# A change to a kernel

A Trainium2 kernel in raw Bass. Each change is traced through the code before it is run; then its result is given, and at the end why.

## The inputs

From the reference program:

~~~python
kernel_name = 'mk_xattn_seq_d4_seqx_r4_c09a52'
~~~

The reference program's inputs, by name, type and shape:

~~~text
x: float32 [8, 112, 256]
ctx_1024: float32 [8, 375, 256]
mask_Bx1xSxS2_ff0: float32 [8, 1, 112, 375]
L0_xattn_sa_ln_g: float32 [256]
L0_xattn_sa_ln_b: float32 [256]
L0_xattn_sa_in_w: float32 [768, 256]
L0_xattn_sa_in_b: float32 [768]
L0_xattn_sa_out_w: float32 [256, 256]
L0_xattn_sa_out_b: float32 [256]
L0_xattn_ca_q_ln_g: float32 [256]
L0_xattn_ca_q_ln_b: float32 [256]
L0_xattn_ca_kv_ln_g: float32 [256]
L0_xattn_ca_kv_ln_b: float32 [256]
L0_xattn_ca_in_w: float32 [768, 256]
L0_xattn_ca_in_b: float32 [768]
L0_xattn_ca_out_w: float32 [256, 256]
L0_xattn_ca_out_b: float32 [256]
L0_xattn_moe_ln_g: float32 [256]
L0_xattn_moe_ln_b: float32 [256]
L0_xattn_router_w: float32 [8, 256]
L0_xattn_router_b: float32 [8]
L0_xattn_e_fc1_w: float32 [8, 1024, 256]
L0_xattn_e_fc1_b: float32 [8, 1024]
L0_xattn_e_fc2_w: float32 [8, 256, 1024]
L0_xattn_e_fc2_b: float32 [8, 256]
L1_xattn_ln1a_g: float32 [256]
L1_xattn_ln1a_b: float32 [256]
L1_xattn_ln1b_g: float32 [256]
L1_xattn_ln1b_b: float32 [256]
L1_xattn_ln2a_g: float32 [256]
L1_xattn_ln2a_b: float32 [256]
L1_xattn_ln2b_g: float32 [256]
L1_xattn_ln2b_b: float32 [256]
L1_xattn_sa_qw: float32 [256, 256]
L1_xattn_sa_qb: float32 [256]
L1_xattn_sa_kw: float32 [256, 256]
L1_xattn_sa_kb: float32 [256]
L1_xattn_sa_vw: float32 [256, 256]
L1_xattn_sa_vb: float32 [256]
L1_xattn_sa_pw: float32 [256, 256]
L1_xattn_sa_pb: float32 [256]
L1_xattn_ca_qw: float32 [256, 256]
L1_xattn_ca_qb: float32 [256]
L1_xattn_ca_kw: float32 [256, 256]
L1_xattn_ca_kb: float32 [256]
L1_xattn_ca_vw: float32 [256, 256]
L1_xattn_ca_vb: float32 [256]
L1_xattn_ca_pw: float32 [256, 256]
L1_xattn_ca_pb: float32 [256]
L1_xattn_m1_w1: float32 [256, 1024]
L1_xattn_m1_b1: float32 [1024]
L1_xattn_m1_w2: float32 [1024, 256]
L1_xattn_m1_b2: float32 [256]
L1_xattn_m2_w1: float32 [256, 1024]
L1_xattn_m2_b1: float32 [1024]
L1_xattn_m2_w2: float32 [1024, 256]
L1_xattn_m2_b2: float32 [256]
L2_xattn_s1: float32 [256]
L2_xattn_wq_c: float32 [256, 16, 64]
L2_xattn_wk_c: float32 [256, 4, 64]
L2_xattn_wv_c: float32 [256, 4, 64]
L2_xattn_wo_c: float32 [1024, 256]
L2_xattn_s2: float32 [256]
L2_xattn_w1_1: float32 [256, 2048]
L2_xattn_w2_1: float32 [1024, 256]
L2_xattn_s3: float32 [256]
L2_xattn_wq_s: float32 [256, 16, 64]
L2_xattn_wk_s: float32 [256, 4, 64]
L2_xattn_wv_s: float32 [256, 4, 64]
L2_xattn_wo_s: float32 [1024, 256]
L2_xattn_s4: float32 [256]
L2_xattn_w1_2: float32 [256, 2048]
L2_xattn_w2_2: float32 [1024, 256]
L3_xattn_ln1_w: float32 [256]
L3_xattn_ln2_w: float32 [256]
L3_xattn_Wq: float32 [256, 1024]
L3_xattn_Wk: float32 [256, 256]
L3_xattn_Wv: float32 [256, 256]
L3_xattn_Wo: float32 [1024, 256]
L3_xattn_Wgate: float32 [256, 1024]
L3_xattn_Wup: float32 [256, 1024]
L3_xattn_Wdown: float32 [1024, 256]
~~~

## The kernel

This version passes the check below. Parts that the changes do not touch are left out, as marked.

~~~python
from contextlib import ExitStack
import numpy as np
import concourse.bass as bass
from concourse import mybir
F32 = mybir.dt.float32
I32 = mybir.dt.int32
ALU = mybir.AluOpType
ACT = mybir.ActivationFunctionType
AX_X = mybir.AxisListType.X
P = 128
B, S, D = 8, 112, 256
T = 375
KC, KP = 3, 125
H, HG = 16, 4
DC = D // P
E, FF = 8, 1024
FC = FF // P
HALF = B // 2 * S
NEG = -1.0e30
class Attn:
    def __init__(self, name, dh, cross, kind, eps, norm_ctx=False, mask=None, qk=None, qkv_bias=False, out_bias=None,
                 reads_ctx=False):
        self.name, self.dh, self.cross, self.kind, self.eps = name, dh, cross, kind, eps
        self.norm_ctx, self.mask, self.qk, self.qkv_bias, self.out_bias = norm_ctx, mask, qk, qkv_bias, out_bias
        self.reads_ctx = reads_ctx
        self.nk = T if cross else S
# ... lines 27 to 35 stand in the diff
        self.nprobs = 4
# ... lines 37 to 42 stand in the diff
            self.dve = {0: ["norm"], 2: ["cnorm"]} if norm_ctx else {0: ["norm"]}
        elif dh == 16:
            self.plan = {1: ["XT"], 2: ["Q", "K0"], 3: ["V0"]}
            self.dve = {0: ["norm"], 1: ["stats"]} if reads_ctx else {0: ["norm"]}
        elif cross:
# ... lines 48 to 54 stand in the diff
                self.dve = {0: ["norm"], 2: ["cnorm"],
# ... lines 56 to 63 stand in the diff
    def in_bank(self, bank, before=None):
        end = len(self.pieces) if before is None else self.pieces.index(before)
        return sum(self.bank_of[x] == bank for x in self.pieces[:end])
class Mlp:
    def __init__(self, name, kind, eps, act, out_bias=None, experts=1):
        self.name, self.kind, self.eps, self.act, self.out_bias, self.experts = name, kind, eps, act, out_bias, experts
BLOCKS = [
# ... lines 71 to 73 left out
    Attn("L1_sa", 16, False, "ln", 1e-6, mask="causal", qkv_bias=True, out_bias=2),
# ... lines 75 to 77 left out
    Attn("L2_ca", 64, True, "rms", 1e-6, qk="norm"),
    Mlp("L2_m1", "rms", 1e-6, "swiglu"),
    Attn("L2_sa", 64, False, "rms", 1e-6, qk="norm"),
    Mlp("L2_m2", "rms", 1e-6, "swiglu"),
    Attn("L3_ca", 64, True, "rms", 1e-6, norm_ctx=True, mask="input", qk="rope"),
# ... lines 83 to 86 left out
    def __init__(self, i, o):
        self.i, self.o = i, o
    def __add__(self, k):
        return Batch(self.i, self.o + k)
def parity(m):
    return (m if isinstance(m, int) else m.o) % 2
# ... lines 93 to 110 stand in the diff
            at["qk"] += B * bool(blk.qk)
            at["ctx"] += B // 2 * (blk.cross or blk.reads_ctx)
            at["mask"] += B // 2 * (blk.mask == "input")
            at["wat"] += 1
        else:
            at["xn"] += 1
            at["out"] += B * (1 if blk.experts == 1 else blk.experts + 1)
            at["ff"] += blk.experts * 2 * FC
            at["hh"] += 4
            at["wml"] += 1
# ... lines 121 to 123 left out
def columns():
    at, n = {}, 0
    def put(name, width):
        nonlocal n
        at[name] = n
        n += width
    for blk in BLOCKS:
# ... lines 131 to 133 left out
        if isinstance(blk, Attn):
# ... lines 135 to 159 left out
def build(nc, x, ctx, mask, consts, rows, b2, rbias, attn_w, mlp_w, out):
    with ExitStack() as es:
        def sb(name, shape, dt=F32):
            return es.enter_context(nc.sbuf_tensor(name, shape, dt))
        def sem(name):
            return es.enter_context(nc.semaphore(name))
# ... lines 166 to 172 left out
        xn = sb("xn", [S, D])
        wat = sb("wat", [P, 5 * FF])
        wml = sb("wml", [P, 8 * FF + 2 * FC])
# ... lines 176 to 186 left out
        sizes = dict(qz=2 * H * S, kT=2 * DC * T, pT=4 * KC * HG * S, probs=6 * 448, ms=2 * 448, oT=8 * S,
                     cn=KC * D, hT=DC * S, cT=DC * T, qt=FF, kt=KC * D, sq=FF)
        arena = sb("arena", [P, sum(sizes.values())])
        view, a0 = {}, 0
# ... lines 191 to 193 left out
        qz = view["qz"].rearrange("p (t h s) -> p t h s", t=2, h=H)
        kT = view["kT"].rearrange("p (t c k) -> p t c k", t=2, c=DC)
        pT = view["pT"].rearrange("p (t k h s) -> p t k h s", t=4, k=KC, h=HG)
        probs = view["probs"].rearrange("p (t k) -> p t k", t=6)
        ms = view["ms"].rearrange("p (t k) -> p t k", t=2)
        oT = view["oT"].rearrange("p (c s) -> p c s", s=S)
        cn = view["cn"].rearrange("p (k d) -> p k d", k=KC)
        hT = view["hT"].rearrange("p (c s) -> p c s", c=DC)
        cT = view["cT"].rearrange("p (c k) -> p c k", c=DC)
        qt, sq = view["qt"], view["sq"]
        kt = view["kt"].rearrange("p (k d) -> p k d", k=KC)
# ... lines 205 to 217 left out
        big1 = gsc[:, 256:768].rearrange("p (b i j) -> p b i j", b=B, i=E)
        gcur = gsc[:, 224:240].rearrange("p (t b) -> p t b", t=2)
        gT = arena[0:E, g1 + 4 * HALF + 1024:g1 + 4 * HALF + 1024 + B * S]
        big2 = sb("big2", [S, 512])[:, :].rearrange("p (b i j) -> p b i j", b=B, i=E)
        gates = sb("gates", [S, E, B])
        rstd8 = sb("rstd8", [S, B])
# ... lines 224 to 231 stand in the diff
        wat_loaded = [sem("wat_loaded0"), sem("wat_loaded1")]
        wml_loaded = [sem("wml_loaded0"), sem("wml_loaded1")]
        ctx_loaded = [sem("ctx_loaded0"), sem("ctx_loaded1")]
        mask_loaded = [sem("mask_loaded0"), sem("mask_loaded1")]
# ... lines 236 to 242 stand in the diff
        qk_ready = sem("qk_ready")
        kr_ready = sem("kr_ready")
        rope_step = sem("rope_step")
        scored, masked, maxed = sem("scored"), sem("masked"), sem("maxed")
# ... lines 247 to 252 stand in the diff
        h_full, h_done = sem("h_full"), sem("h_done")
        gate_full, gate_exp, gate_ready = sem("gate_full"), sem("gate_exp"), sem("gate_ready")
        gt_full, gt_done = sem("gt_full"), sem("gt_done")
        block = es.enter_context(nc.Block())
        PREV_CROSS = {}
        last = None
        for n, blk in enumerate(BLOCKS):
            if isinstance(blk, Attn) and blk.cross:
                PREV_CROSS[n] = last
                last = n
        ATTN = [n for n, blk in enumerate(BLOCKS) if isinstance(blk, Attn)]
        MLPS = [n for n, blk in enumerate(BLOCKS) if isinstance(blk, Mlp)]
        def wat_at(n):
            return (5 * FF // 2) * (ATTN.index(n) % 2) if BLOCKS[n].dh == 16 else 0
        def attn_weights(n):
            blk, o = BLOCKS[n], wat_at(n)
            dq = blk.cq * P
            wq = wat[:, o:o + DC * dq].rearrange("p (k n) -> p k n", k=DC)
            o += DC * dq
            wk = wat[:, o:o + DC * D].rearrange("p (k n) -> p k n", k=DC)
            o += DC * D
            wv = wat[:, o:o + DC * D].rearrange("p (k n) -> p k n", k=DC)
            o += DC * D
            wo = wat[:, o:o + blk.cq * D].rearrange("p (k n) -> p k n", k=blk.cq)
# ... lines 277 to 280 left out
        def mlp_weights(n, half=None):
# ... lines 282 to 284 left out
            w1 = wml[:, o:o + DC * w1n].rearrange("p (k n) -> p k n", k=DC)
            o += DC * w1n
            w2 = wml[:, o:o + FC * D].rearrange("p (f n) -> p f n", f=FC)
# ... lines 288 to 307 left out
        def batches(eng, body):
            body(0)
            with eng.Fori(0, B // 2 - 1) as i:
                body(Batch(i, 1))
                body(Batch(i, 2))
            body(B - 1)
            body(B)
        def count(base, per, b, k=0):
            if isinstance(b, int):
                return b * per + (base + k)
            return b.i * (2 * per) + max(b.o * per + base + k, 1)
        def more(b):
            return not isinstance(b, int) or b < B - 1
        def lagged(b, s, lag, units):
            b, s = (b, s - lag) if s >= lag else (b + -1, s - lag + units)
            return None if isinstance(b, int) and not 0 <= b < B else (b, s)
# ... lines 324 to 333 left out
        def wait(eng, s, value):
            if isinstance(value, int) and value <= 0:
                return
            eng.wait_ge(s, value)
        @block.sync
        def _(sp):
            def load_attn(n):
# ... lines 341 to 345 left out
                sp.dma_start(wat[:, o:o + attn_width(blk)], attn_w[n]).then_inc(wat_loaded[i % 2], 16)
            def load_mlp(n):
# ... lines 348 to 351 left out
                sp.dma_start(wml[:, WH * half:WH * half + mlp_width(blk)], mlp_w[n]).then_inc(wml_loaded[half], 16)
            def load_context(n):
# ... lines 354 to 363 left out
                for m in range(B):
# ... lines 365 to 368 left out
                    elif m >= 2:
                        if blk.norm_ctx:
                            sp.wait_ge(cn_ready, st["cn"] + m - 1)
                        else:
                            sp.wait_ge(w_full, st["w"] + (m - 2) * np_ + blk.pieces.index("CT1") + 1)
                        if blk.mask == "input":
                            sp.wait_ge(masked, st["masked"] + (m - 1) * blk.units)
# ... lines 376 to 379 left out
            sp.dma_start(bias_rows[:, :, :], rows.partition_broadcast(P)).then_inc(loaded, 16)
            sp.dma_start(rb_row[:, :], rbias.partition_broadcast(P)).then_inc(loaded, 16)
# ... lines 382 to 404 left out
        def _(pe):
            def attention(n):
                blk, st = BLOCKS[n], START[n]
                np_, units, gu, lag = len(blk.pieces), blk.units, blk.gu, blk.lag
                wq, wk, wv, wo = attn_weights(n)
                mm = nc.tensor.matmul
                def piece(m, name, outs_before):
# ... lines 412 to 414 left out
                    wait(pe, done, value - 1)
                    if outs_before is not None and blk.bank_of[name] == 0:
                        wait(pe, out_done, outs_before)
# ... lines 418 to 421 left out
                    if name == "XT":
                        pe.wait_ge(xn_ready, count(st["xn"], 1, m, 1))
# ... lines 424 to 426 left out
                    elif name in ("CT0", "CT1"):
                        c = int(name[2])
                        if blk.norm_ctx:
                            pe.wait_ge(cn_ready, count(st["cn"], 1, m, 1))
                        else:
                            pe.wait_ge(ctx_loaded[par], half * 16 + (st["ctx"] * 16 + 16))
# ... lines 433 to 448 left out
                    elif name in ("V0", "V1", "KP0", "KP1"):
# ... lines 450 to 452 left out
                        for i, q in enumerate(chunks):
                            for k2 in range(DC):
                                last = mm(ps[0:blk.kp, W_BANK, i * D:(i + 1) * D], kv[:, k2, q * blk.kp:(q + 1) * blk.kp],
                                          w[:, k2], start=k2 == 0, stop=k2 == DC - 1)
                    elif name in ("QP0", "QP1"):
                        i = int(name[2])
                        for k2 in range(DC):
                            last = mm(ps[0:S, W_BANK, :], hT[:, k2], wq[:, k2, i * 512:(i + 1) * 512],
                                      start=k2 == 0, stop=k2 == DC - 1)
                    elif name in ("QT0", "QT1"):
                        i = int(name[2])
                        if i == 0:
                            pe.wait_ge(qk_ready, count(st["qk"], 1, m, 1))
                        for r in range(4):
                            last = nc.tensor.transpose(ps[:, W_BANK, r * S:(r + 1) * S],
                                                       qt[0:S, (4 * i + r) * P:(4 * i + r + 1) * P], ident[0:S, 0:S])
                    elif name in ("KT0", "KT1"):
                        c = int(name[2])
                        if c == 0:
                            pe.wait_ge(*((kr_ready, count(0, 1, m, 1)) if blk.qk == "rope" else (qk_ready, count(st["qk"], 1, m, 1))))
                        for q in range(blk.kc):
                            last = nc.tensor.transpose(ps[:, W_BANK, q * blk.kp:(q + 1) * blk.kp],
                                                       kt[0:blk.kp, q, c * P:(c + 1) * P], ident[0:blk.kp, 0:blk.kp])
                    last.then_inc(w_full, 1)
                def scores(b, s):
                    free = masked if blk.mask else exped
                    base = st["masked"] if blk.mask else st["unit"]
# ... lines 480 to 485 stand in the diff
                                  qz[:, parity(b), head_of(u) if blk.dh == 16 else u],
# ... lines 487 to 494 stand in the diff
                            o = (i * blk.kc + q) * S
                            last = nc.tensor.transpose(ps[0:blk.kp, T_BANK + s % 2, o:o + S],
                                                       buf[:, i * blk.nk + q * blk.kp:i * blk.nk + (q + 1) * blk.kp],
# ... lines 498 to 504 stand in the diff
                        wait_evacuated(pe, blk, st, b, [x for x in blk.pieces if x[0] == "V"])
                    if g == 3 and blk.no == 2:
                        pe.wait_ge(o_done, count(st["o"], blk.no, b, 1))
                    kp = blk.kp
                    for q in range(blk.kc):
                        if blk.dh == 16:
                            for i in range(HG):
                                c = g // 2
                                last = mm(ps[32 * i:32 * i + 32, O_BANK, c * S:(c + 1) * S], vz16[0:kp, par, q, head_of(g * HG + i)],
                                          pT[0:kp, g % 4, q, i], start=g % 2 == 0 and q == 0,
                                          stop=g % 2 == 1 and q == blk.kc - 1, skip_group_check=True)
                        else:
# ... lines 517 to 522 stand in the diff
                    k = sum(blk.bank_of[x] == 0 for x in blk.early) if more(prep + -1) else 0
                    wait(pe, w_done[0], count(st["w0"], blk.in_bank(0), prep, k))
                    for c in range(blk.cq):
                        last = mm(ps[0:S, W_BANK, 0:D], oT[:, c], wo[:, c], start=c == 0, stop=c == blk.cq - 1)
                    last.then_inc(out_full, 1)
                pe.wait_ge(wat_loaded[st["wat"] % 2], 16 * (st["wat"] // 2 + 1))
                for name in blk.pieces:
                    piece(0, name, None)
                def body(b):
# ... lines 532 to 545 stand in the diff
                batches(pe, body)
            def feed_forward(n):
                blk, st = BLOCKS[n], START[n]
                mm = nc.tensor.matmul
                glu = blk.act != "gelu"
                pe.wait_ge(xn_ready, st["xn"] + 1)
                for b2_ in range(B // 2):
                    for c in range(DC):
                        for j in range(2):
                            last = nc.tensor.transpose(ps[:, T_BANK + b2_, (c * 2 + j) * S:(c * 2 + j + 1) * S],
                                                       xnA[:, 2 * b2_ + j, c * P:(c + 1) * P], ident[0:S, 0:S])
                    last.then_inc(h_full, 1)
                pe.wait_ge(h_done, st["hh"] + 4)
                if blk.experts > 1:
                    rw = cs("rw", DC * E).rearrange("p (k e) -> p k e", k=DC)
                    for b in range(B):
                        for k2 in range(DC):
                            last = mm(ps[0:S, T_BANK, b * E:(b + 1) * E], hA[:, k2, b * S:(b + 1) * S], rw[:, k2],
# ... lines 564 to 566 left out
                    for b in range(B):
                        last = nc.tensor.transpose(ps[0:E, T_BANK + 1 + b // 4, (b % 4) * S:(b % 4 + 1) * S], gates[:, :, b],
# ... lines 569 to 576 left out
                def expert(base_f, base_o, w1, w2, e_wait):
                    e_wait()
                    nb = 4
                    for half in range(2):
                        for f in range(FC):
# ... lines 582 to 591 left out
                            else:
                                wait(pe, f_done, base_f + (t - 1))
# ... lines 594 to 611 left out
                if blk.experts == 1:
                    w1, w2, _ = mlp_weights(n)
# ... lines 614 to 616 left out
                else:
                    with pe.Fori(0, E // 2) as i:
                        for half in range(2):
                            w1, w2, _ = mlp_weights(n, half)
# ... lines 621 to 624 left out
            for n, blk in enumerate(BLOCKS):
                wait(pe, out_done, START[n]["out"])
                (attention if isinstance(blk, Attn) else feed_forward)(n)
        @block.scalar
        def _(act):
            go = nc.scalar.activation
            def attention(n):
                blk, st = BLOCKS[n], START[n]
                np_, units, lag, nk = len(blk.pieces), blk.units, blk.lag, blk.nk
                kp = blk.kp
                def piece(m, name):
# ... lines 636 to 638 left out
                    act.wait_ge(w_full, count(st["w"], np_, m, k + 1))
# ... lines 640 to 652 left out
                    elif name in ("K0", "K1"):
                        for i, c in enumerate([int(name[1])] if blk.cross else range(DC)):
                            last = go(kT[:, par, c, 0:nk], W[:, i * S:i * S + nk], ACT.Identity,
                                      bias=cs(blk.name + "_bk", DC)[:, c:c + 1])
                    elif name in ("V0", "V1"):
                        chunks = ([0, 1] if name == "V0" else [2]) if blk.cross else [0]
                        for i, q in enumerate(chunks):
                            src = W[0:kp, i * D:(i + 1) * D]
                            if blk.dh == 16:
                                dst = vz[0:kp, par, q * H * 32:(q + 1) * H * 32]
                                dst = bass.AP(tensor=dst.tensor, offset=dst.offset, ap=[list(dst.ap[0]), [64, 8], [48, 2], [1, 16]])
                                last = go(dst, src.rearrange("p (a z d) -> p a z d", z=2, d=16), ACT.Copy)
                            else:
                                last = go(vz64[0:kp, par, q], src, ACT.Copy)
                    elif name in ("QP0", "QP1"):
                        i = int(name[2])
                        last = go(qt[0:S, i * 512:(i + 1) * 512], W[0:S], ACT.Copy)
                    elif name in ("KP0", "KP1"):
                        chunks = ([0, 1] if name == "KP0" else [2]) if blk.cross else [0]
                        last = go(kt[0:kp, chunks[0]:chunks[-1] + 1], W[0:kp, 0:len(chunks) * D].rearrange("p (k d) -> p k d", d=D),
                                  ACT.Copy)
                    elif name in ("QT0", "QT1"):
                        i = int(name[2])
                        for z in range(2):
                            last = go(qz[:, par, 8 * i + 4 * z:8 * i + 4 * z + 4], W[:, 0:4 * S].rearrange("p (r s) -> p r s", s=S),
                                      ACT.Identity, scale=cs("mask64", 2)[:, z:z + 1])
                    elif name in ("KT0", "KT1"):
                        c = int(name[2])
# ... lines 681 to 688 stand in the diff
                        last = go(probs[0:S, s % blk.nprobs, i * nk:(i + 1) * nk], src[:, i * nk:(i + 1) * nk], ACT.Exp,
                                  bias=negmax[:, u:u + 1], accum_out=rowsum[:, u:u + 1])
                    last.then_inc(exped, 1)
                def evacuate(b, o):
                    act.wait_ge(av_done, count(st["group"], 4 // blk.wg, b, 4 if blk.no == 1 else o + 1))
                    if blk.dh == 16:
                        for c in range(DC):
                            last = go(oT[:, c], ps[:, O_BANK, c * S:(c + 1) * S], ACT.Identity,
                                      bias=cs(blk.name + "_bv", DC)[:, c:c + 1])
                    else:
                        last = go(oT[:, 4 * o:4 * o + 4], ps[:, O_BANK, 0:4 * S].rearrange("p (r s) -> p r s", s=S), ACT.Copy)
                    last.then_inc(o_done, 1)
                for name in blk.pieces:
                    piece(0, name)
                def body(b):
                    for s in steps(b, blk, lag + 1):
# ... lines 705 to 711 stand in the diff
                            elif blk.no == 2 and g % 2 == 1:
                                evacuate(at[0], g // 2)
                        if more(b):
                            for name in blk.plan.get(s, []):
                                piece(b + 1, name)
                batches(act, body)
            def feed_forward(n):
                blk, st = BLOCKS[n], START[n]
                for b2_ in range(B // 2):
                    act.wait_ge(h_full, st["hh"] + b2_ + 1)
                    for c in range(DC):
                        bias = cs(blk.name + "_b", DC)[:, c:c + 1] if blk.kind == "ln" else 0.0
                        last = go(hA[:, c, 2 * b2_ * S:(2 * b2_ + 2) * S], ps[:, T_BANK + b2_, c * 2 * S:(c + 1) * 2 * S],
                                  ACT.Identity, bias=bias, scale=cs(blk.name + "_g", DC)[:, c:c + 1])
                    last.then_inc(h_done, 1)
                if blk.experts > 1:
                    act.wait_ge(gate_exp, 1)
                    go(lexp, rank, ACT.Exp).then_inc(gate_exp, 1)
                    act.wait_ge(gt_full, 1)
                    for h in range(2):
                        last = go(gT[:, h * HALF:(h + 1) * HALF], ps[0:E, T_BANK + 1 + h, 0:HALF], ACT.Copy)
                    last.then_inc(gt_done, 1)
                def expert(base_f, base_o, b1):
                    for half in range(2):
                        for f in range(FC):
# ... lines 737 to 739 left out
                            if blk.act == "gelu":
                                if t == 0:
                                    act.wait_ge(out_full, base_o)
                                go(G[:, f, cols], ps[:, t % 4, 0:HALF], ACT.Gelu, bias=b1[:, f:f + 1]).then_inc(f_done, 1)
                            elif blk.act == "silu":
                                if t >= 2:
                                    act.wait_ge(f_done, base_f + (t - 1))
                                go(ta[:, t % 2], ps[:, 2 * (t % 2), 0:HALF], ACT.Silu).then_inc(f_act, 1)
                            else:
                                act.wait_ge(fu_read, base_f2 + (t + 1))
                                go(tb[:, t % 2], ta[:, t % 2], ACT.Sigmoid, scale=1.702).then_inc(f_act, 1)
# ... lines 751 to 763 left out
            for n, blk in enumerate(BLOCKS):
                wait(act, out_done, START[n]["out"])
                (attention if isinstance(blk, Attn) else feed_forward)(n)
        @block.vector
        def _(dve):
# ... lines 769 to 820 left out
            def attention(n):
                blk, st = BLOCKS[n], START[n]
                np_, units, lag, nk, kp = len(blk.pieces), blk.units, blk.lag, blk.nk, blk.kp
                gu = blk.gu
# ... lines 825 to 827 left out
                def extra(name, m, link):
                    par, half = parity(m), pair(m)
                    if name == "stats":
                        dve.wait_ge(ctx_loaded[par], half * 16 + (st["ctx"] * 16 + 16))
# ... lines 832 to 835 left out
                    elif name == "norm":
                        if not isinstance(m, int) or m > 0:
                            dve.wait_ge(w_full, count(st["w"], np_, m, blk.pieces.index("XT") + 1 - np_))
                        one = slice(m, m + 1) if isinstance(m, int) else bass.ds(m.i * 2 + m.o, 1)
                        mean = mv8[0:S, one, 0:1].rearrange("p b o -> p (b o)")
                        normalise(xn[:, :], xs(m), blk.kind, rstd8[:, one], mean).then_inc(xn_ready, 1)
                    elif name == "cnorm":
                        dve.wait_ge(ctx_loaded[par], half * 16 + (st["ctx"] * 16 + 16))
                        if not isinstance(m, int) or m > 0:
                            dve.wait_ge(w_full, count(st["w"], np_, m, blk.pieces.index("CT1") + 1 - np_))
# ... lines 846 to 849 left out
                    elif name == "qsq":
                        dve.wait_ge(*evacuated(blk, st, m, "QP1"))
# ... lines 852 to 869 left out
                    elif name == "ksc":
                        k3 = kt[0:kp, 0:blk.kc].rearrange("p k (h d) -> p (k h) d", d=64)
                        v.tensor_tensor(k3, k3, rstd[0:kp, H:H + 4 * blk.kc].unsqueeze(2).broadcast_to([kp, 4 * blk.kc, 64]),
                                        ALU.mult).then_inc(qk_ready, 1)
                    elif name in ("kr0", "kr1", "kr2", "kr3"):
                        k4 = kt[0:KP].rearrange("p k (h d) -> p k h d", d=64)
                        s4 = sq[0:KP, 0:KC * D].rearrange("p (k h d) -> p k h d", k=KC, d=64)
                        for q in range(KC):
                            cos = cs("cosk", KC * 64, KP)[:, q * 64:(q + 1) * 64].unsqueeze(1)
                            sin = cs("sink", KC * 64, KP)[:, q * 64:(q + 1) * 64].unsqueeze(1)
                            if name == "kr0":
                                if q == 0:
                                    dve.wait_ge(*evacuated(blk, st, m, "KP1"))
# ... lines 883 to 892 left out
                def piece(m, name):
# ... lines 894 to 896 left out
                    dve.wait_ge(w_full, count(st["w"], np_, m, k + 1))
                    m16 = cs("mask16", 8).unsqueeze(2).broadcast_to([P, 8, S])
                    for i, c in enumerate(range(DC) if name == "Q" else [int(name[1])]):
                        W = ps[:, blk.w_banks[blk.bank_of[name]], i * S:(i + 1) * S]
                        last = v.scalar_tensor_tensor(qz[:, par, 8 * c:8 * c + 8], W.unsqueeze(1).broadcast_to([P, 8, S]),
                                                      cs(blk.name + "_bq", DC)[:, c:c + 1], m16, ALU.add, ALU.mult)
                    last.then_inc(w_done[blk.bank_of[name]], 1)
                def maxima(b, s):
                    par, half = parity(b), pair(b)
                    dve.wait_ge(scored, count(st["unit"], units, b, s + 1))
                    src = ps[0:S, S_BANK + s % blk.s_banks, 0:blk.heads * nk].rearrange("p (h k) -> p h k", k=nk)
                    if blk.mask:
                        wait(dve, exped, count(st["unit"], units, b, s - 1))
                        if blk.mask == "input":
                            if s == 0:
                                dve.wait_ge(mask_loaded[par], half * 16 + 16)
                            add = mask_sb[:, par].unsqueeze(1)
                        else:
                            add = cs("causal", S, S).unsqueeze(1).broadcast_to([S, HG, S])
                        dst = ms[0:S, s % 2, 0:blk.heads * nk].rearrange("p (h k) -> p h k", k=nk)
                        v.tensor_tensor(dst, src, add, ALU.add).then_inc(masked, 1)
                        dve.wait_ge(masked, count(st["masked"], units, b, s + 1))
                        src = dst
                    v.tensor_reduce(negmax[:, s * blk.heads:(s + 1) * blk.heads], src, AX_X, ALU.max, negate=True).then_inc(maxed, 1)
                def reciprocals(b, s):
                    dve.wait_ge(exped, count(st["unit"], units, b, s + 1))
# ... lines 923 to 929 stand in the diff
                    if blk.cross:
                        last = v.tensor_copy(pT[0:kp, g % 4, :, s % HG], T_[:, 0:KC * S].rearrange("p (k s) -> p k s", s=S))
# ... lines 932 to 937 stand in the diff
                    if blk.out_bias is not None:
                        links[0](v.tensor_tensor(xo[:, 0], W, bias_rows[0:S, blk.out_bias], ALU.add))
                        v.tensor_tensor(xs(b), xo[:, 0], xs(b), ALU.add).then_inc(out_done, 1)
                    else:
                        v.tensor_tensor(xs(b), W, xs(b), ALU.add).then_inc(out_done, 1)
                link = Links(chain[0])
# ... lines 944 to 946 left out
                for s in range(units):
                    for name in blk.dve.get(s, []):
                        extra(name, 0, link)
                    for name in blk.plan.get(s, []):
# ... lines 951 to 954 left out
                def body(b):
                    if b == 0:
                        link = Links(start + c0)
                    elif b == B:
                        link = Links(start + B * c0 + (B - 1) * cu + context.k)
                    else:
                        link = Links(count(start + c0 - cu, c0 + cu, b))
                    links[0] = link
                    if blk.reads_ctx and b == B - 1:
                        dve.wait_ge(ctx_read, B)
# ... lines 965 to 978 stand in the diff
                            for name in blk.dve.get(s, []):
                                extra(name, b + 1, link)
                            for name in blk.plan.get(s, []):
                                piece(b + 1, name)
                    if b == B:
                        chain[0] = start + B * (c0 + cu) + context.k
                batches(dve, body)
            def feed_forward(n):
# ... lines 987 to 992 left out
                if blk.experts > 1:
                    dve.wait_ge(gate_full, 1)
                    link(v.tensor_tensor(logits, ps[0:S, T_BANK, 0:B * E].rearrange("p (b e) -> p b e", b=B),
                                         rb_row[0:S].rearrange("p (b e) -> p b e", b=B), ALU.add))
# ... lines 997 to 1014 left out
                    for b in range(B):
                        dve.wait_ge(out_full, st["out"] + b + 1)
                        v.tensor_tensor(X[:, b], ps[0:S, T_BANK + b % 2, 0:D], X[:, b], ALU.add).then_inc(out_done, 1)
                    chain[0] += link.k
                    base = chain[0]
                    with dve.Fori(0, E // 2) as i:
# ... lines 1021 to 1023 left out
                        for half in range(2):
                            for b in range(B):
                                dve.wait_ge(out_full, i * (2 * B) + (st["out"] + B + half * B + b + 1))
                                v.scalar_tensor_tensor(X[:, b], ps[0:S, T_BANK + b % 2, 0:D], gcur[:, half, b:b + 1], X[:, b],
                                                       ALU.mult, ALU.add).then_inc(out_done, 1)
                    chain[0] += E // 2
                    return
                if blk.act != "gelu":
                    ba, bf = GLU_BASE[n]
                    for t in range(2 * FC):
                        half, f = t // FC, t % FC
                        cols = slice(half * HALF, (half + 1) * HALF)
                        dve.wait_ge(f_full, st["ff"] + t + 1)
                        g_ps, u_ps = ps[:, 2 * (t % 2), 0:HALF], ps[:, 2 * (t % 2) + 1, 0:HALF]
                        if blk.act == "swiglu":
# ... lines 1039 to 1041 left out
                            link(v.scalar_tensor_tensor(tc[:, t % 2], tc[:, t % 2], 1.0, ta[:, t % 2], ALU.add, ALU.mult))
                            dve.wait_ge(f_act, ba + t + 1)
                            v.tensor_tensor(G[:, f, cols], tc[:, t % 2], tb[:, t % 2], ALU.mult).then_inc(f_done, 1)
                        else:
                            dve.wait_ge(f_act, ba + t + 1)
                            v.tensor_tensor(G[:, f, cols], u_ps, ta[:, t % 2], ALU.mult).then_inc(f_done, 1)
                for b in range(B):
                    dve.wait_ge(out_full, st["out"] + b + 1)
                    W = ps[0:S, T_BANK + b % 2, 0:D]
                    if blk.out_bias is not None:
                        link(v.tensor_tensor(xo[:, b % 2], W, bias_rows[0:S, blk.out_bias], ALU.add))
                        v.tensor_tensor(X[:, b], xo[:, b % 2], X[:, b], ALU.add).then_inc(out_done, 1)
                    else:
                        v.tensor_tensor(X[:, b], W, X[:, b], ALU.add).then_inc(out_done, 1)
                chain[0] += link.k
            v.memset(var[:, :], 1.0).then_inc(step, 1)
            dve.wait_ge(step, 1)
            chain[0] = 1
            dve.wait_ge(loaded, NLOAD)
            for n, blk in enumerate(BLOCKS):
                wait(dve, out_done, START[n]["out"])
# ... lines 1063 to 1068 stand in the diff
                np_, units, nk = len(blk.pieces), blk.units, blk.nk
                s3 = sq[0:S].rearrange("p (h d) -> p h d", d=64)
                q3 = qt[0:S].rearrange("p (h d) -> p h d", d=64)
                def rotate(name, m):
                    k = int(name[2])
                    cos = cs("cosq", 64, S).unsqueeze(1)
                    sin = cs("sinq", 64, S).unsqueeze(1)
                    if k == 0:
                        pool.wait_ge(*evacuated(blk, st, m, "QP1"))
                    if k < 2:
                        d, o = slice(32 * k, 32 * k + 32), slice(32 - 32 * k, 64 - 32 * k)
                        ins = pool.tensor_tensor(sr3[:, :, d], q3[:, :, o], sin[:, :, d].broadcast_to([S, H, 32]), ALU.mult)
                    elif k < 4:
                        h = slice(8 * (k - 2), 8 * (k - 1))
                        if k == 2:
                            pool.wait_ge(rope_step, count(0, 4, m, 2))
                        ins = pool.tensor_tensor(q3[:, h], q3[:, h], cos.broadcast_to([S, 8, 64]), ALU.mult)
                    else:
                        h = slice(8 * (k - 4), 8 * (k - 3))
                        if k == 4:
                            pool.wait_ge(rope_step, count(0, 4, m, 4))
                        ins = pool.tensor_tensor(q3[:, h], q3[:, h], sr3[:, h], ALU.add)
                    if k < 4:
                        ins.then_inc(rope_step, 1)
# ... lines 1093 to 1099 stand in the diff
                order = [x for s in sorted(blk.pool) for x in blk.pool[s]]
                for name in order:
                    rotate(name, 0)
                def body(b):
                    for s in steps(b, blk, 0):
                        if more(b):
# ... lines 1106 to 1112 stand in the diff
                    wait(pool, out_done, START[n]["out"])
                    attention(n)
def pack_columns(a):
    return a.reshape(-1, P).T
def chunked(w):
    k = w.shape[0] // P
    return w.reshape(k, P, -1).transpose(1, 0, 2).reshape(P, -1)
def kernel(**inputs):
# ... lines 1121 to 1137 left out
    for blk, pre in (("L0_sa", "sa"), ("L0_ca", "ca")):
# ... lines 1139 to 1178 left out
    w1, w2, b1 = a[L0 + "e_fc1_w"], a[L0 + "e_fc2_w"], a[L0 + "e_fc1_b"]
# ... lines 1180 to 1196 left out
~~~

## The check

Each version is built for the chip and then run in the instruction-level simulator with its race detector on. The run must end, and the outputs must be finite and agree with the reference within bounds. A version can fail by a data race, a semaphore race, a deadlock, NaN or inf, wrong values, a read of memory that it has not written, or a refusal by the build. The simulator fills memory that was never written with NaN and refuses most reads of bytes that still belong to an earlier tile.

## Change 1, to the kernel above

~~~diff
--- before.py
+++ after.py
@@ -27,9 +27,10 @@
         self.kp = KP if cross else S
         self.kc = KC if cross else 1
         self.cq = H * dh // P
-        self.heads = 1 if cross else HG
-        self.units = H // self.heads
-        self.gu = HG // self.heads
+        self.keys_first = qk == "norm"
+        self.heads = 1 if cross and not self.keys_first else HG
+        self.units = 4 * self.kc if self.keys_first else H // self.heads
+        self.gu = self.units // 4
         self.no = 1 if dh == 16 else 2
         self.wg = 1 if dh == 16 else 2
         self.lag = 3 if cross else 2
@@ -37,6 +38,10 @@
         self.s_banks = 4 if cross else 2
         self.w_banks = [7] if cross else [7, 2]
         self.out_step = 5 if cross else 3
+        if self.keys_first:
+            self.lag = 2 if cross else 1
+            self.w_banks = [7, 5] if cross else [7, 5, 2, 3]
+            self.out_step = 3 if cross else 2
         self.dve, self.pool = {}, {}
         if dh == 16 and cross:
             self.plan = {2: ["XT"], 4: ["CT0"], 6: ["Q0"], 8: ["CT1"], 9: ["Q1"], 11: ["K0"], 12: ["K1"], 13: ["V0"], 14: ["V1"]}
@@ -48,7 +53,9 @@
             self.plan = {2: ["CT0"], 3: ["CT1"], 4: ["XT"], 6: ["QP0"], 7: ["QP1"], 8: ["KP0"], 9: ["KP1"],
                          10: ["V0"], 11: ["V1"], 12: ["QT0"], 13: ["QT1"], 14: ["KT0"], 15: ["KT1"]}
             if qk == "norm":
-                self.dve = {0: ["norm"], 7: ["qsq"], 8: ["qss"], 9: ["ksq", "kss"], 10: ["rsq"], 11: ["qsc", "ksc"]}
+                self.plan = {0: ["CT0"], 1: ["CT1"], 2: ["XT"], 3: ["KP0"], 4: ["KP1", "QP0"], 5: ["QP1"], 6: ["V0"], 7: ["V1"],
+                             9: ["QT0"], 10: ["QT1"], 11: ["KT0", "KT1"]}
+                self.dve = {0: ["norm"], 5: ["ksq", "kss"], 6: ["qsq", "qss"], 7: ["rsq"], 8: ["qsc", "ksc"]}
             else:
                 self.plan = {4: ["XT"], 6: ["QP0"], 7: ["QP1"], 8: ["CT0"], 9: ["CT1"], 10: ["KP0"], 11: ["KP1"],
                              12: ["V0"], 13: ["V1"], 14: ["QT0", "QT1"], 15: ["KT0", "KT1"]}
@@ -56,8 +63,8 @@
                             11: ["kr0"], 12: ["kr1"], 13: ["kr2"], 14: ["kr3"]}
                 self.pool = {8: ["qr0"], 9: ["qr1"], 10: ["qr2"], 11: ["qr3"], 12: ["qr4"], 13: ["qr5"]}
         else:
-            self.plan = {1: ["XT", "QP0", "QP1"], 2: ["KP0", "V0"], 3: ["QT0", "QT1", "KT0", "KT1"]}
-            self.dve = {0: ["norm"], 2: ["qsq", "qss", "ksq", "kss", "rsq", "qsc", "ksc"]}
+            self.plan = {0: ["XT", "QP0", "QP1"], 1: ["KP0", "V0"], 3: ["QT0", "QT1", "KT0", "KT1"]}
+            self.dve = {0: ["norm"], 1: ["qsq", "qss", "ksq", "kss", "rsq", "qsc", "ksc"]}
         self.pieces = [x for s in sorted(self.plan) for x in self.plan[s]]
         self.bank_of = {x: i % len(self.w_banks) for i, x in enumerate(self.pieces)}
         self.early = [x for s in sorted(self.plan) if s < self.out_step for x in self.plan[s]]
@@ -93,18 +100,20 @@
 def pair(m):
     return m // 2 if isinstance(m, int) else m.i + m.o // 2
 def starts():
-    at = dict(w=0, w0=0, w1=0, out=0, xn=0, cn=0, unit=0, masked=0, group=0, o=0, qk=0, ctx=0, mask=0, ff=0, hh=0, wat=0, wml=0)
+    at = dict(w=0, w0=0, w1=0, w2=0, w3=0, turn=0, pair=0, out=0, xn=0, cn=0, unit=0, masked=0, group=0, o=0, qk=0, ctx=0, mask=0, ff=0, hh=0, wat=0, wml=0)
     rows = []
     for blk in BLOCKS:
         rows.append(dict(at))
         if isinstance(blk, Attn):
             at["w"] += B * len(blk.pieces)
-            at["w0"] += B * blk.in_bank(0)
-            at["w1"] += B * blk.in_bank(1)
+            for w in range(4):
+                at[f"w{w}"] += B * blk.in_bank(w)
             at["out"] += B
             at["xn"] += B
             at["cn"] += B * blk.norm_ctx
             at["unit"] += B * blk.units
+            at["turn"] += B * blk.units * (not blk.keys_first)
+            at["pair"] += B * 2 * blk.keys_first
             at["masked"] += B * blk.units * bool(blk.mask)
             at["group"] += B * H // HG // blk.wg
             at["o"] += B * blk.no
@@ -224,8 +233,12 @@
         stat8, mv8 = sb("stat8", [S, B, 6]), sb("mv8", [S, B, 2])
         tc = arena[:, a0 - 2 * HALF:a0].rearrange("p (t n) -> p t n", t=2)
         sr3 = sb("rotated", [S, FF])[:, :].rearrange("p (h d) -> p h d", d=64)
+        psums = sb("psums", [KP, HG, HG * S])
+        ones = sb("ones", [P, 64])
+        inverse = view["probs"][:, 0:HG * S]
         ps = es.enter_context(nc.psum_tensor("ps", [P, 8, 512], F32))
         S_BANK, T_BANK, O_BANK, W_BANK = 0, 4, 6, 7
+        L_BANK = 4
         cs = lambda name, n=1, p=P: cst[0:p, COL[name]:COL[name] + n]
         ident = cs("ident", P)
         loaded = sem("loaded")
@@ -236,7 +249,7 @@
         stored = sem("stored")
         zeroed = sem("zeroed")
         w_full = sem("w_full")
-        w_done = [sem("w_done0"), sem("w_done1")]
+        w_done = [sem(f"w_done{w}") for w in range(4)]
         out_full, out_done = sem("out_full"), sem("out_done")
         ctx_read = sem("ctx_read")
         xn_ready, cn_ready = sem("xn_ready"), sem("cn_ready")
@@ -247,6 +260,8 @@
         exped, recipd, scaled = sem("exped"), sem("recipd"), sem("scaled")
         transposed, turned = sem("transposed"), sem("turned")
         av_done, o_done = sem("av_done"), sem("o_done")
+        part_summed, summed = sem("part_summed"), sem("summed")
+        inverted = sem("inverted")
         step = sem("step")
         f_full, f_act, f_done = sem("f_full"), sem("f_act"), sem("f_done")
         fu_read = sem("fu_read")
@@ -480,6 +495,11 @@
                     wait(pe, free, count(base, units, b, s - blk.s_banks + 1))
                     if s == 0:
                         wait_evacuated(pe, blk, st, b, [x for x in blk.pieces if x in ("Q", "Q0", "Q1", "K0", "K1", "QT0", "QT1", "KT0", "KT1")])
+                    if blk.keys_first:
+                        g, q = divmod(s, blk.kc)
+                        mm(ps[0:blk.kp, S_BANK + s % blk.s_banks, 0:HG * S], kT[:, parity(b), g // 2, q * blk.kp:(q + 1) * blk.kp],
+                           qz[:, parity(b), HG * g:HG * (g + 1)], start=True, stop=True).then_inc(scored, 1)
+                        return
                     for i in range(blk.heads):
                         u = s * blk.heads + i
                         last = mm(ps[0:S, S_BANK + s % blk.s_banks, i * blk.nk:(i + 1) * blk.nk],
@@ -487,8 +507,8 @@
                                   kT[:, parity(b), u // 8, 0:blk.nk], start=True, stop=True)
                     last.then_inc(scored, 1)
                 def turn(b, s):
-                    pe.wait_ge(scaled, count(st["unit"], units, b, s + 1))
-                    wait(pe, turned, count(st["unit"], units, b, s - 1))
+                    pe.wait_ge(scaled, count(st["turn"], units, b, s + 1))
+                    wait(pe, turned, count(st["turn"], units, b, s - 1))
                     buf = probs[0:S, s % blk.nprobs]
                     for i in range(blk.heads):
                         for q in range(blk.kc):
@@ -498,7 +518,12 @@
                                                        ident[0:S, 0:S])
                     last.then_inc(transposed, 1)
                 def weigh(b, g):
-                    pe.wait_ge(turned, count(st["unit"], units, b, (g + 1) * gu))
+                    if not blk.keys_first:
+                        pe.wait_ge(turned, count(st["turn"], units, b, (g + 1) * gu))
+                    elif blk.kc > 1:
+                        pe.wait_ge(summed, count(0, 4, b, g + 1))
+                    else:
+                        pe.wait_ge(exped, count(st["unit"], units, b, g + 1))
                     par = parity(b)
                     if g == blk.wg - 1:
                         wait(pe, o_done, count(st["o"], blk.no, b))
@@ -517,6 +542,11 @@
                             for z in range(2):
                                 last = mm(ps[64 * z:64 * z + 64, O_BANK, 0:HG * S], vz64[0:kp, par, q, (g - 1 + z) * 64:(g + z) * 64],
                                           pT[0:kp, (g - 1 + z) % 4, q], start=q == 0, stop=q == blk.kc - 1, skip_group_check=True)
+                    if blk.keys_first:
+                        for z in range(2):
+                            sums = psums[0:kp, g - 1 + z] if blk.kc > 1 else pT[0:kp, g - 1 + z, 0]
+                            last = mm(ps[64 * z:64 * z + 64, L_BANK, 0:HG * S], ones[0:kp], sums, start=True, stop=True,
+                                      skip_group_check=True)
                     last.then_inc(av_done, 1)
                 def project(b, prep):
                     pe.wait_ge(o_done, count(st["o"], blk.no, b, blk.no))
@@ -532,14 +562,14 @@
                     for s in steps(b, blk, blk.out_step + 1):
                         if b != B:
                             scores(b, s)
+                        if s == blk.out_step and b != 0:
+                            project(b + -1, min(b + 1, B) if isinstance(b, int) else b + 1)
                         at = lagged(b, s, lag, units)
-                        if at:
+                        if at and not blk.keys_first:
                             turn(*at)
-                        at = lagged(b, s, lag + 1, units)
+                        at = lagged(b, s, lag + 1 - blk.keys_first, units)
                         if at and at[1] % (gu * blk.wg) == gu * blk.wg - 1:
                             weigh(at[0], at[1] // gu)
-                        if s == blk.out_step and b != 0:
-                            project(b + -1, min(b + 1, B) if isinstance(b, int) else b + 1)
                         if more(b):
                             for name in blk.plan.get(s, []):
                                 piece(b + 1, name, count(st["out"], 1, b) if name not in blk.early else None)
@@ -681,8 +711,15 @@
                         last = go(kT[:, par, c, 0:nk], W[:, 0:nk], ACT.Copy)
                     last.then_inc(w_done[blk.bank_of[name]], 1)
                 def exps(b, s):
-                    act.wait_ge(maxed, count(st["unit"], units, b, s + 1))
-                    wait(act, transposed, count(st["unit"], units, b, s - blk.nprobs + 1))
+                    if blk.keys_first:
+                        act.wait_ge(scored, count(st["unit"], units, b, s + 1))
+                        g, q = divmod(s, blk.kc)
+                        wait(act, av_done, count(st["group"], 2, b, g // 2 - 1))
+                        go(pT[0:kp, g, q], ps[0:kp, S_BANK + s % blk.s_banks, 0:HG * S].rearrange("p (h s) -> p h s", s=S), ACT.Exp)\
+                            .then_inc(exped, 1)
+                        return
+                    act.wait_ge(maxed, count(st["turn"], units, b, s + 1))
+                    wait(act, transposed, count(st["turn"], units, b, s - blk.nprobs + 1))
                     src = ms[0:S, s % 2] if blk.mask else ps[0:S, S_BANK + s % blk.s_banks]
                     for i in range(blk.heads):
                         u = s * blk.heads + i
@@ -705,7 +742,7 @@
                         if b != B:
                             exps(b, s)
                         at = lagged(b, s, lag + 1, units)
-                        if at and at[1] % blk.gu == blk.gu - 1:
+                        if at and not blk.keys_first and at[1] % blk.gu == blk.gu - 1:
                             g = at[1] // blk.gu
                             if blk.no == 1 and g == 3:
                                 evacuate(at[0], 0)
@@ -923,7 +960,7 @@
                     us = slice(s * blk.heads, (s + 1) * blk.heads)
                     v.reciprocal(rinv[:, us], rowsum[:, us]).then_inc(recipd, 1)
                 def copy_turned(b, s):
-                    dve.wait_ge(transposed, count(st["unit"], units, b, s + 1))
+                    dve.wait_ge(transposed, count(st["turn"], units, b, s + 1))
                     g = s // gu
                     wait(dve, av_done, count(st["group"], 4 // blk.wg, b, g - 3 if blk.wg == 1 else g // 2 - 1))
                     T_ = ps[0:kp, T_BANK + s % 2]
@@ -932,6 +969,24 @@
                     else:
                         last = v.tensor_copy(pT[0:kp, g % 4, 0], T_[:, 0:HG * S].rearrange("p (h s) -> p h s", s=S))
                     last.then_inc(turned, 1)
+                def add_chunks(b, s):
+                    g, q = divmod(s, blk.kc)
+                    if q == 0:
+                        return
+                    dve.wait_ge(exped, count(st["unit"], units, b, s + 1))
+                    new = pT[0:kp, g, q].rearrange("p h s -> p (h s)")
+                    if q == 1:
+                        v.tensor_tensor(psums[0:kp, g], pT[0:kp, g, 0].rearrange("p h s -> p (h s)"), new, ALU.add)\
+                            .then_inc(part_summed, 1)
+                    else:
+                        dve.wait_ge(part_summed, count(0, 4, b, g + 1))
+                        v.tensor_tensor(psums[0:kp, g], psums[0:kp, g], new, ALU.add).then_inc(summed, 1)
+                def divide(b, p):
+                    dve.wait_ge(av_done, count(st["group"], 2, b, p + 1))
+                    v.reciprocal(inverse, ps[:, L_BANK, 0:HG * S]).then_inc(inverted, 1)
+                    dve.wait_ge(inverted, count(st["pair"], 2, b, p + 1))
+                    v.tensor_tensor(oT[:, 4 * p:4 * p + 4], ps[:, O_BANK, 0:HG * S].rearrange("p (r s) -> p r s", s=S),
+                                    inverse.rearrange("p (r s) -> p r s", s=S), ALU.mult).then_inc(o_done, 1)
                 def update(b):
                     dve.wait_ge(out_full, count(st["out"], 1, b, 1))
                     W = ps[0:S, W_BANK, 0:D]
@@ -965,14 +1020,18 @@
                         context_statistics(context)
                         link = links[0] = Links(context.base + context.k)
                     for s in steps(b, blk, blk.out_step + 1):
-                        if b != B:
+                        if b != B and not blk.keys_first:
                             maxima(b, s)
                         at = lagged(b, s, 1, units)
-                        if at:
+                        if at and not blk.keys_first:
                             reciprocals(*at)
+                        elif at and blk.kc > 1:
+                            add_chunks(*at)
                         at = lagged(b, s, lag, units)
-                        if at:
+                        if at and not blk.keys_first:
                             copy_turned(*at)
+                        elif at and at[1] % (2 * gu) == 2 * gu - 1:
+                            divide(at[0], at[1] // (2 * gu))
                         if s == blk.out_step and b != 0:
                             update(b + -1)
                         if more(b):
@@ -1063,6 +1122,7 @@
                 (attention if isinstance(blk, Attn) else feed_forward)(n)
         @block.gpsimd
         def _(pool):
+            pool.memset(ones[:, :], 1.0)
             pool.memset(vz[:, :, :], 0.0).then_inc(zeroed, 1)
             def attention(n):
                 blk, st = BLOCKS[n], START[n]
@@ -1093,7 +1153,7 @@
                     elif k == 5:
                         ins.then_inc(qk_ready, 1)
                 def scale(b, s):
-                    pool.wait_ge(recipd, count(st["unit"], units, b, s + 1))
+                    pool.wait_ge(recipd, count(st["turn"], units, b, s + 1))
                     p3 = probs[0:S, s % blk.nprobs, 0:blk.heads * nk].rearrange("p (h k) -> p h k", k=nk)
                     r3 = rinv[:, s * blk.heads:(s + 1) * blk.heads].unsqueeze(2).broadcast_to([S, blk.heads, nk])
                     pool.tensor_tensor(p3, p3, r3, ALU.mult).then_inc(scaled, 1)
@@ -1106,7 +1166,8 @@
                             for name in blk.pool.get(s, []):
                                 rotate(name, b + 1)
                         scale(b, s)
-                batches(pool, body)
+                if not blk.keys_first:
+                    batches(pool, body)
             pool.wait_ge(loaded, NLOAD)
             for n, blk in enumerate(BLOCKS):
                 if isinstance(blk, Attn):
~~~

### Trace

1. Hunks in order.
- Attn: `keys_first` for `qk == "norm"` (L2_ca, L2_sa), with new heads, units and gu.
- Cross: lag 2, `w_banks` [7,5], out_step 3. Self: lag 1, [7,5,2,3], out_step 2.
- Plans and dve steps are reordered.
- `starts`: keys w2, w3, turn, pair.
- Buffers `psums` [125,4,448], `ones` [128,64], `inverse` over probs; PSUM `L_BANK` 4.
- Semaphores: four w_done, part_summed, summed, inverted.
- PE: transposed scores, turn on the "turn" base, new weigh waits and sums, project moved ahead of turn and weigh.
- ACT: exps write pT; evacuate is skipped.
- DVE: add_chunks and divide; maxima, reciprocals and copy_turned skipped.
- Pool: ones memset; batches skipped.

2. Shapes. Cross: kc=3, units=12, gu=3. Self: kc=1, units=4, gu=1. Scores are [125 or 112, 448], and 448 fp32 fit one 2 KiB bank. Unit s=3g+q takes heads 4g..4g+3 and `kT[..., g//2]`; the old code used u//8, the same chunk. `pT[0:kp, g, q]` is [kp,4,112], in the self block the shape the old copy filled. Head order in O_BANK is unchanged.

3. PSUM map. Cross: scores 0-3, sums 4, W 5 and 7, O 6. Self: scores 0-1, W 2, 3, 5, 7, sums 4, O 6. No overlap. T_BANK is 4 and 5 in other attention blocks and more in the MLPs, but each engine waits `out_done, START[n]["out"]` before a block.

4. Does the new denominator bank mix partial sums? The two `ones` matmuls write partitions 0-63 and 64-127, with start=True and stop=True each. The Trainium skill's PSUM page limits a clear to the quadrants written, so the second does not disturb the first.

5. Semaphore bases. In keys-first blocks maxed, recipd, scaled, transposed and turned receive no increments. Every printed wait on those five uses st["turn"], which grows only for the other blocks. scored and exped keep "unit": 12 per batch, or 4, matching one increment per unit. av_done gets two per batch; "group" grows 16//4//2=2. o_done gets two from divide, with no=2. inverted gets two, and "pair" grows 2B. summed and part_summed have base 0, right if L2_ca is the only cross norm block; some BLOCKS lines are left out.

6. pT reuse. exps for g=0,1 waits av_done 2b-1, for g=2,3 2b. The last reader of slot g is pair g//2 of b-1, numbered 2(b-1)+g//2+1, equal in both cases. At b=3 these are 5 and 6. DVE's reads of pT precede summed, which that weigh awaited. psums[g] is rewritten after an exped that itself followed av_done, so it is covered too.

7. Read after write on DVE. The q=2 add reads psums from q=1 and waits `part_summed, count(0, 4, b, g + 1)`. The multiply in divide waits inverted. Reuse of `inverse`: the next weigh waits o_done (2b for g=1, 2b+1 for g=3), so the next reciprocal follows the last multiply. L_BANK and O_BANK are released by the same waits.

8. Does divide(b,0) overwrite oT while project(b-1) reads it? In self, weigh(b,1) is due at s=2 and project(b-1) also at s=2. The moved code issues project first. Matmuls complete in program order, as the TensorE page states, so av_done of that weigh implies project has finished reading. In cross, project is at s=3 and weigh(b,1) at s=7.

9. Self schedule, middle b. PE s=0: scores, weigh(b-1,3) on exped 4b, then XT. DVE s=0: divide(b-1,1) on that av_done, then norm, which feeds XT. ACT s=0: exps(b,0) on scored and av_done 2b-1, then XT, QP0, QP1. DVE s=1 needs QP1 and KP0, both issued by PE by s=1. PE s=2: scores(b,2) on exped 4b+1; project on o_done 2b and w_done[0] with two early pieces (XT, V0); weigh(b,1) on exped 4b+2. DVE s=2: divide(b,0), then update(b-1). No cycle.

10. Cross schedule. DVE s=0 adds unit 11 of b-1; PE s=1 weighs pair 1 on summed 4b; DVE s=1 divides; project at s=3 finds CT0 and XT in bank 0, k=2. ksq at 5 follows KP1 at 4, qsq at 6 follows QP1 at 5, QT0 at 9 follows ksc at 8. Weigh(b,1) at s=7 needs add of unit 5, done at DVE s=6. exps(b,6) waits av_done 2b, given at PE s=1. The highest plan step, 11, lies under 12 units.

11. Ends. b=0: lagged gives None. b=B: PE and DVE presumably run out_step+1 steps (4 or 3), covering the last add, weigh (s=1 or 0), divide and project. `more` is false, so k=0 and prep is B: all w0 increments exist.

12. Late bank-0 pieces (cross from KP1, self KT1) wait for out_done of update(b-1), so project's result in bank 7 is read before they write.

13. Double buffers. V(b+1) is written after weigh(b-1,3): PE reaches V0 at s=6 (self s=1), after weigh at s=1 (self s=0), and ACT waits its w_full. qz and kT pieces come later than all scores of b-1.

14. Does project's move hurt the other blocks? L1_sa: project(b-1) at s=3 needs o_done from ACT s=2; turn(b,1) and weigh(b,0) follow. dh 16 cross and L3_ca: o_done comes near ACT step 3, project at 5. exps(b,4) needs turn(b,0), at PE s=3 already. None of project's waits needs a turn now behind it.

15. Who writes `ones` before PE reads it? Pool's memset has no increment, but the vz memset after it raises zeroed, and Pool's later scaled increments, awaited by PE in turn() of earlier blocks, follow it. Each Q7 core takes its instructions in turn and completion needs all eight, so the first memset has landed.

16. Operands. Each DVE instruction in divide has one PSUM input; outputs are fp32 in SBUF; Pool touches no PSUM. `inverse` in probs has no other user in these blocks. Exp without a maximum: q and k are normalised per head, so overflow at about 88 looks unlikely, though the weights are not printed.

17. Growth is 7168+256 bytes per partition; the total cannot be formed. Also unseen: `evacuated` and `wait_evacuated` for banks 2 and 3, and the links around qss and kss, now in another order in cross. Nothing printed shows a fault there.

18. Weighing. The riskiest new access is divide's write of oT against project's read in L2_sa, closed by `project(...)` issued ahead of `weigh(...)` and divide's av_done wait. No printed line yields a failure; the remainder is risk in hidden helpers and space. The forecast is that the version passes.

Verdict before the run: it passes the check (chance of passing: 80 in 100).

### Result

The version passed the check.

## Why change 1 passed

A near version failed with a data race:

~~~text
RaceCondition: Single-core race (core 0)
WRITE(arena) without proper synchronization with prior op READ(arena) which is PE instruction #5014, but this WRITE is only synchronized with PE instructions through #5013.
Prior Instruction I-4674 :  PE Matmult wait:S[w_done0]>=R[PE_tmp_4671] out=[dt.float32@ps_set+3584:[[4096, 112], [1, 256]]] in=[dt.float32@wat_set+3072:[[5120, 128], [1, 256]], dt.float32@arena_set+14044:[[19498, 128], [1, 112]]] start_tensor_calc=True stop_tensor_calc=False tile_size=(128, 128) tile_position=(0, 0) 
[cut]
~~~

From that version to this one:

~~~diff
--- before.py
+++ after.py
@@ -563,4 +563,6 @@
                         if b != B:
                             scores(b, s)
+                        if s == blk.out_step and b != 0:
+                            project(b + -1, min(b + 1, B) if isinstance(b, int) else b + 1)
                         at = lagged(b, s, lag, units)
                         if at and not blk.keys_first:
@@ -569,6 +571,4 @@
                         if at and at[1] % (gu * blk.wg) == gu * blk.wg - 1:
                             weigh(at[0], at[1] // gu)
-                        if s == blk.out_step and b != 0:
-                            project(b + -1, min(b + 1, B) if isinstance(b, int) else b + 1)
                         if more(b):
                             for name in blk.plan.get(s, []):
~~~

The weakest point is `oT` in the self block L2_sa. There `self.lag` is 1 and `self.out_step` is 2, so at s=2 the PE has both `project(b-1)`, which reads `oT`, and `weigh(b,1)`. `divide(b,0)` on the DVE overwrites `oT[:, 0:4]` after waiting on `av_done` from that weigh and on the DVE's own `inverted`, which says nothing more about the PE. This version issues `project(b + -1, ...)` first. Matmuls complete in program order (skill page), so the weigh's increment also covers project's reads.

The near version issued `project` after `weigh`, so the same increment says nothing about project. Its message fits. The arena offset 14044 is 3584+1500+5376+2688+896, the start of `oT`. The output `ps_set+3584` is bank 7. `wat_set+3072` is 2048+512+512, the first `wo` chunk, and `start_tensor_calc=True` marks c=0. The wait on `w_done0` is project's. The write is synchronised through PE #5013 and the read is #5014, directly after it. The writer is cut off. It is likely the multiply in `divide(b,0)`, with #5013 the last matmul of `weigh(b,1)`.

The deciding rule comes from the code's wait on `av_done`, the page's completion order and the message. In L2_ca project stands at s=3 and `weigh(b,1)` at s=7, so either order there is covered.

On a chip. No chip run of this version is shown, and a pass in the simulator leaves that open.

The trace in hindsight. The forecast was right. Step 8 decided it: it placed project and weigh both at s=2 in the self block, and named the order and the `av_done` wait that close the hazard. Step 18 ranked the same access as riskiest. Step 11 guessed ("presumably run out_step+1 steps") because `steps` is left out. Step 5 assumed that L2_ca is the only cross norm block. Steps 16 and 17 left the weights, the space total, `evacuated` and `wait_evacuated` open. The pass settles that the build found space and that those helpers held in the simulator. It settles the range of Exp only for the test's inputs.

To carry over. When a pipelined kernel shortens a lag, or moves a buffer's writer to another engine, find the increment that releases the writer. Check that every PE reader of the buffer's old contents is issued before the matmul carrying that increment.
